# A change to a kernel

A Trainium2 kernel in Tile for eight cores. Each change is traced through the code before it is run; then its result is given, and at the end why.

## The inputs

From the reference program:

~~~python
kernel_name = 'mk_adaln_d1_jaxref_r8_a389e4'
~~~

The reference program's inputs, by name, type and shape, before any split over the cores:

~~~text
L0_attn_x: bfloat16 [16, 512, 128]
L0_attn_wq: bfloat16 [128, 128]
L0_attn_bq: bfloat16 [128]
L0_attn_wk: bfloat16 [128, 128]
L0_attn_bk: bfloat16 [128]
L0_attn_wv: bfloat16 [128, 128]
L0_attn_bv: bfloat16 [128]
L0_attn_wo: bfloat16 [128, 128]
L0_attn_bo: bfloat16 [128]
L0_ffn_gate_w: bfloat16 [8, 128]
L0_ffn_w1: bfloat16 [8, 128, 128]
L0_ffn_w2: bfloat16 [8, 128, 128]
L0_ffn_w3: bfloat16 [8, 128, 128]
L0_ffn_w1s: bfloat16 [1, 128, 128]
L0_ffn_w2s: bfloat16 [1, 128, 128]
L0_ffn_w3s: bfloat16 [1, 128, 128]
L0_c: bfloat16 [16, 128]
L0_wmod: bfloat16 [128, 768]
~~~

## The kernel

This version passes the check below.

~~~python
from contextlib import ExitStack
from concourse import bass_isa, mybir
import concourse.bass as bass
import concourse.tile as tile
from concourse.libnrt import ArmIdentity
from concourse.replica_groups import get_dma_mask_from_physical
F32 = mybir.dt.float32
BF16 = mybir.dt.bfloat16
ACTF = mybir.ActivationFunctionType
ALU = mybir.AluOpType
AX = mybir.AxisListType
ET = mybir.EngineType
PSUM = bass.MemoryType.PSUM
NB = 2
S = 512
D = 128
H = 16
NW = 8
PAD = 32
NE = 8
BIG = -1.0e30
L_HI, L_LO = 1.0e28, 1.0e-30
SHIFT = 40.0
EPS = 1e-5
SCALE = 8 ** -0.5
NC = 8
ARMS = 256
def _chip(k):
    a = ArmIdentity(k, n=ARMS)
    return [m for m in range(ARMS) if m // 128 == k // 128 and ArmIdentity(m, n=ARMS).pa.rid == a.pa.rid]
_ROUTES = {}
def _route(k, rank):
    if (k, rank) not in _ROUTES:
        src = ArmIdentity(k, n=ARMS).pa
        to = next(a.pa for a in (ArmIdentity(m, n=ARMS) for m in _chip(k)) if a.logical % NC == rank)
        _ROUTES[k, rank] = to, (get_dma_mask_from_physical(src.phys, to.phys) if src.phys != to.phys else 0)
    return _ROUTES[k, rank]
def input_shard_spec():
    c8 = ("core_a", "core_b", "hbm")
    return {"L0_attn_x": (c8, None, None), "L0_c": (c8, None)}
def kernel(tc, ins, outs):
    with ExitStack() as ctx:
        _body(ctx, tc, tc.nc, ins, outs[0])
def _body(ctx, tc, nc, ins, out):
    ent = ctx.enter_context
    cst = ent(tc.tile_pool(name="cst", bufs=1))
    wk = ent(tc.tile_pool(name="wk", bufs=2))
    sp = ent(tc.tile_pool(name="sp", bufs=2, space=PSUM))
    mp = ent(tc.tile_pool(name="mp", bufs=2, space=PSUM))
    pp = ent(tc.tile_pool(name="pp", bufs=2, space=PSUM))
    V, A, T, G = nc.vector, nc.scalar, nc.tensor, nc.gpsimd
    def ct(name, shape, dt=BF16):
        return cst.tile(shape, dt, name=name)
    x = ins["L0_attn_x"]
    xl0 = ct("xl0", [128, 4, D])
    xt = [ct(f"xt{b}", [128, 4, D]) for b in range(NB)]
    cc_ = ct("cc", [128, 2])
    cols = ct("cols", [128, 4])
    gwT = ct("gwT", [128, 8])
    wmod = ct("wmod", [128, 768])
    wsq = ct("wsq", [128, 4, 128])
    w1 = ct("w1", [128, NE + 1, 128])
    w2 = ct("w2", [128, NE + 1, 128])
    w3 = ct("w3", [128, NE + 1, 128])
    ident = ct("ident", [128, 128])
    sel = ct("sel", [128, 64])
    amask = ct("amask", [128, 3, 128])
    bmask = ct("bmask", [128, 8, 64])
    hmask = ct("hmask", [128, 8], F32)
    hmaskw = ct("hmaskw", [128, 8, 64])
    ones1 = ct("ones1", [1, 128])
    onesq = ct("onesq", [128, 128])
    zer = ct("zer", [128, 512])
    epst = ct("epst", [128, 1], F32)
    colf = ct("colf", [128, 4], F32)
    mod = ct("mod", [128, 6, 2], F32)
    gsc = ct("gsc", [128, 2, 2], F32)
    wT = ct("wT", [128, 4, 128])
    sc = ct("sc", [128, 2], F32)
    schi = ct("schi", [128, 2])
    sclo = ct("sclo", [128, 2])
    woG = [ct(f"woG{b}", [128, 128]) for b in range(NB)]
    w2G = [ct(f"w2G{b}", [128, NE + 1, 128]) for b in range(NB)]
    gbr = ct("gbr", [128, 2, 128])
    brow = [ct(f"brow{b}", [1, 128]) for b in range(NB)]
    hT = [ct(f"hT{b}", [128, S + 2 * PAD]) for b in range(NB)]
    kT = [ct(f"kT{b}", [128, S + 2 * PAD]) for b in range(NB)]
    q = [ct(f"q{b}", [128, S]) for b in range(NB)]
    qx = [ct(f"qx{b}", [128, NW, 8, 64]) for b in range(NB)]
    vt = [ct(f"vt{b}", [128, NW, 8, 18]) for b in range(NB)]
    onz = [ct(f"onz{i}", [128, 2, 8, 16]) for i in range(2)]
    rla = ct("rla", [128, NB, NW, 8], F32)
    oT = [ct(f"oT{b}", [128, S]) for b in range(NB)]
    y = [ct(f"y{b}", [128, 4, 128], F32) for b in range(NB)]
    h2T = [ct(f"h2T{b}", [128, 4, 128]) for b in range(NB)]
    gg = [ct(f"gg{b}", [128, 4, 2, 128]) for b in range(NB)]
    gT = [ct(f"gT{b}", [128, 2, 512]) for b in range(NB)]
    gbs = [ct(f"gbs{b}", [128, NE + 1, 512]) for b in range(NB)]
    xg = [ct(f"xg{b}", [128, NE + 1, 512]) for b in range(NB)]
    ob = [ct(f"ob{b}", [128, 4, 128]) for b in range(NB)]
    xh = {k: ct(f"xh{k}", [128, 4, 128]) for k in ("a0", "a1", "m0", "m1")}
    st = {k: ct(f"st{k}", [128, 4, 6], F32) for k in xh}
    mv = {k: ct(f"mv{k}", [128, 4, 2], F32) for k in xh}
    rs = {k: ct(f"rs{k}", [128, 4], F32) for k in xh}
    nm = {k: ct(f"nm{k}", [128, 4], F32) for k in xh}
    def dma(o, i):
        nc.sync.dma_start(out=o, in_=i)
    def loads():
        xa = x[0].rearrange("(j p) d -> p j d", p=128)
        dma(xl0[:, 0:2], xa[:, 0:2])
        dma(cc_[:], ins["L0_c"].rearrange("b d -> d b"))
        dma(wmod[:, 0:256], ins["L0_wmod"][:, 0:256])
        dma(xl0[:, 2:4], xa[:, 2:4])
        dma(wsq[:, 0, :], ins["L0_attn_wq"][:, :])
        dma(wsq[:, 1, :], ins["L0_attn_wk"][:, :])
        dma(cols[:, 0:1], ins["L0_attn_bq"].rearrange("(d o) -> d o", o=1))
        dma(cols[:, 1:2], ins["L0_attn_bk"].rearrange("(d o) -> d o", o=1))
        dma(wsq[:, 2, :], ins["L0_attn_wv"][:, :])
        dma(xt[1][:], x[1].rearrange("(p j) d -> p j d", j=4))
        dma(wmod[:, 256:768], ins["L0_wmod"][:, 256:768])
        dma(wsq[:, 3, :], ins["L0_attn_wo"][:, :])
        dma(cols[:, 2:3], ins["L0_attn_bv"].rearrange("(d o) -> d o", o=1))
        dma(cols[:, 3:4], ins["L0_attn_bo"].rearrange("(d o) -> d o", o=1))
        dma(xt[0][:], x[0].rearrange("(p j) d -> p j d", j=4))
        dma(gwT[:], ins["L0_ffn_gate_w"].rearrange("e d -> d e"))
        for t, n in ((w1, "w1"), (w3, "w3"), (w2, "w2")):
            dma(t[:, 0, :], ins["L0_ffn_" + n + "s"][0])
            dma(t[:, 1:9, :], ins["L0_ffn_" + n].rearrange("e d h -> d e h"))
    def consts1():
        V.memset(zer[:], 0.0)
        V.memset(epst[:], EPS)
        G.memset(ident[:], 0.0)
        G.affine_select(out=ident[:], in_=ident[:], pattern=[[-1, 128]], compare_op=ALU.not_equal,
                        fill=1.0, base=0, channel_multiplier=1)
        V.memset(ones1[:], 1.0)
        V.memset(onesq[:], 1.0)
        V.memset(amask[:, 1, :], SHIFT / SCALE / -BIG)
        V.tensor_tensor(sel[:], ident[:, 0:64], ident[:, 64:128], ALU.add)
        V.tensor_scalar(bmask[:], sel[:].unsqueeze(1).to_broadcast([128, 8, 64]), BIG, None, ALU.mult)
        for hb in (0, 64):
            am = amask[hb:hb + 64, 1, :]
            G.affine_select(out=am, in_=am, pattern=[[1, 128]], compare_op=ALU.is_ge,
                            fill=1.0, base=0, channel_multiplier=-1)
            G.affine_select(out=am, in_=am, pattern=[[-1, 128]], compare_op=ALU.is_ge,
                            fill=1.0, base=64, channel_multiplier=1)
        for t in (hT[0], kT[0]):
            G.memset(t[:, 0:PAD], 0.0)
            G.memset(t[:, PAD + S:], 0.0)
        G.tensor_copy(amask[:, 0, :], amask[:, 1, :])
        G.memset(amask[:, 0, 0:32], 1.0)
        G.tensor_copy(amask[:, 2, :], amask[:, 1, :])
        G.memset(amask[:, 2, 96:128], 1.0)
        for b in range(NB):
            G.memset(vt[b][:, :, :, 16:17], 1.0)
            V.memset(gg[b][:], 0.0)
        for t in onz:
            G.memset(t[:], 0.0)
        for t in (hT[1], kT[1]):
            G.memset(t[:, 0:PAD], 0.0)
            G.memset(t[:, PAD + S:], 0.0)
    def consts2():
        V.tensor_reduce(hmask[:], sel[:].rearrange("p (j d) -> p j d", d=8), AX.X, ALU.add)
        V.tensor_copy(hmaskw[:], hmask[:].unsqueeze(2).to_broadcast([128, 8, 64]))
    def bn(k, src, js):
        for j in js:
            V.bn_stats(st[k][:, j, :], src[:, j, :])
    def aggr(k, js):
        for j in js:
            V.bn_aggr(mv[k][:, j, :], st[k][:, j, :])
    def rstd(k, js):
        sl = slice(js[0], js[-1] + 1)
        A.activation(rs[k][:, sl], mv[k][:, sl, 1], ACTF.Ln, bias=epst[:])
        A.activation(rs[k][:, sl], rs[k][:, sl], ACTF.Exp, scale=-0.5)
    nwt = {}
    def newton(k):
        if k not in nwt:
            nwt[k] = [ct(f"{n}{k}", [128, 4], F32) for n in ("nu", "num", "ny", "nt")]
        u, um, yy, t = nwt[k]
        I32 = mybir.dt.int32
        out = [
            lambda: V.tensor_scalar(u[:], mv[k][:, :, 1], EPS, None, ALU.add),
            lambda: V.tensor_scalar(um[:], u[:], -0.5, None, ALU.mult),
            lambda: V.tensor_scalar(t[:].bitcast(I32), u[:].bitcast(I32), 1, None, ALU.logical_shift_right),
            lambda: V.tensor_scalar(yy[:].bitcast(I32), t[:].bitcast(I32), -1, 0x5f3759df, ALU.mult, ALU.add),
        ]
        for i in range(3):
            dst = rs[k] if i == 2 else yy
            out += [
                lambda: V.tensor_tensor(t[:], yy[:], yy[:], ALU.mult),
                lambda: V.tensor_tensor(t[:], t[:], um[:], ALU.mult),
                lambda dst=dst: V.scalar_tensor_tensor(dst[:], t[:], 1.5, yy[:], ALU.add, ALU.mult),
            ]
        return out
    def norm_v(k, src, js):
        for j in js:
            V.tensor_scalar(xh[k][:, j, :], src[:, j, :], mv[k][:, j, 0:1], rs[k][:, j:j + 1],
                            ALU.subtract, ALU.mult)
    def norm_g(k, src, js):
        sl = slice(js[0], js[-1] + 1)
        G.tensor_tensor(nm[k][:, sl], mv[k][:, sl, 0], rs[k][:, sl], ALU.mult)
        G.tensor_scalar(nm[k][:, sl], nm[k][:, sl], -1.0, None, ALU.mult)
        for j in js:
            G.tensor_scalar(xh[k][:, j, :], src[:, j, :], rs[k][:, j:j + 1], nm[k][:, j:j + 1],
                            ALU.mult, ALU.add)
    def xposes(k, js):
        ps = mp.tile([128, 4, 128], BF16, name="xhT", tag="m")
        for j in js:
            T.transpose(ps[:, j, :], xh[k][:, j, :], ident[:])
        return ps
    def silu_c1():
        A.activation(sc[:], cc_[:], ACTF.Exp, scale=-1.0)
        V.tensor_scalar(sc[:], sc[:], 1.0, None, ALU.add)
    def silu_c2():
        V.reciprocal(sc[:], sc[:])
    def silu_c3():
        V.tensor_tensor(schi[:], sc[:], cc_[:], ALU.mult)
    def silu_c4():
        V.tensor_tensor(sc[:], sc[:], cc_[:], ALU.mult)
    def silu_c5():
        V.tensor_tensor(sclo[:], sc[:], schi[:], ALU.subtract)
    mod2 = []
    fil = []
    def fill(n):
        if not fil:
            fil.append(pp.tile([128, 512], F32, name="fil", tag="po"))
        for _ in range(n):
            T.matmul(fil[0][:], lhsT=zer[:, 0:128], rhs=zer[:], start=True, stop=True)
    def mod_mm(blks, parts, pool, tag):
        ps = pool.tile([128, 6, 2], F32, name="mod_ps", tag=tag)
        for blk in blks:
            for k, s in enumerate(parts):
                T.matmul(ps[:, blk, :], lhsT=wmod[:, blk * 128:(blk + 1) * 128], rhs=s[:],
                         start=k == 0, stop=k == len(parts) - 1)
        return ps
    def qkv_half(h):
        cs = slice(PAD + 256 * h, PAD + 256 * h + 256)
        pq = mp.tile([128, 256], F32, name="pqh", tag="m")
        pk = mp.tile([128, 256], F32, name="pkh", tag="m")
        T.matmul(pk[:], lhsT=wT[:, 1, :], rhs=hT[0][:, cs], start=True, stop=True)
        T.matmul(pq[:], lhsT=wT[:, 0, :], rhs=hT[0][:, cs], start=True, stop=True)
        V.tensor_scalar(kT[0][:, cs], pk[:], colf[:, 1:2], None, ALU.add)
        A.activation(q[0][:, 256 * h:256 * h + 256], pq[:], ACTF.Identity, bias=colf[:, 0:1])
    def v_mm(b, w0, w1_):
        pv = mp.tile([128, 4, 8, 16], F32, name="pvp", tag="m")
        for w in range(w0, w1_):
            T.matmul(pv[:, w - w0], lhsT=hT[b][:, 64 * w:64 * w + 128], rhs=wT[:, 2, :], start=True, stop=True)
        return pv
    def qx_w(b, w, eng=V):
        eng.tensor_tensor(qx[b][:, w], q[b][:, 64 * w:64 * w + 64].unsqueeze(1).to_broadcast([128, 8, 64]),
                          hmaskw[:], ALU.mult)
    ptile, po_t = {}, {}
    def qk(g):
        b, w = divmod(g, NW)
        s = sp.tile([128, 2, 512], F32, name="s", tag="s")
        var = 0 if w == 0 else (2 if w == NW - 1 else 1)
        for gr in range(2):
            r = slice(64 * gr, 64 * gr + 64)
            T.matmul(s[:, gr, :], lhsT=kT[b][r, 64 * w:64 * w + 128], rhs=qx[b][r, w], start=True, stop=False)
        for gr in range(2):
            r = slice(64 * gr, 64 * gr + 64)
            T.matmul(s[:, gr, :], lhsT=amask[r, var, :], rhs=bmask[r], start=False, stop=True)
        return s
    def qk_exp(g):
        s = qk(g)
        p = wk.tile([128, 1024], BF16, name="p", tag="p", bufs=4)
        A.activation(p[:], s[:], ACTF.Exp, scale=SCALE)
        ptile[g] = p
    def slow_window(g):
        s = qk(g)
        sb = wk.tile([128, 1024], F32, name="slow_s", tag="slow_s", bufs=1)
        mx = wk.tile([128, 1024], F32, name="slow_m", tag="slow_m", bufs=1)
        V.tensor_copy(sb[:], s[:].rearrange("p g n -> p (g n)"))
        G.partition_all_reduce(mx[:], sb[:], 128, bass_isa.ReduceOp.max)
        V.tensor_tensor(sb[:], sb[:], mx[:], ALU.subtract)
        p = wk.tile([128, 1024], BF16, name="p", tag="p", bufs=4)
        A.activation(p[:], sb[:], ACTF.Exp, scale=SCALE)
        ptile[g] = p
    def pv(g):
        b, w = divmod(g, NW)
        if w % 2 == 0:
            po_t[g // 2] = pp.tile([128, 2, 8, 17], F32, name="po", tag="po")
        po = po_t[g // 2]
        for i in range(8):
            T.matmul(po[:, w % 2, i, :], lhsT=ptile[g][:, 128 * i:128 * i + 128], rhs=vt[b][:, w, i, 0:17],
                     start=True, stop=True)
    def onorm(pr):
        b, w2_ = divmod(pr, 4)
        po = po_t[pr]
        r_ = rla[:, b, 2 * w2_:2 * w2_ + 2, :]
        V.reciprocal(r_, po[:, :, :, 16])
        on = onz[pr % 2]
        for hh in range(2):
            r = slice(64 * hh, 64 * hh + 64)
            V.tensor_tensor(on[r, :, :, 8 * hh:8 * hh + 8], po[r, :, :, 8 * hh:8 * hh + 8],
                            r_[r].unsqueeze(3).to_broadcast([64, 2, 8, 8]), ALU.mult)
    def otr(pr):
        b, w2_ = divmod(pr, 4)
        pt = mp.tile([128, 2, 64], F32, name="pt", tag="m")
        for wi in range(2):
            T.matmul(pt[:, wi, :], lhsT=onz[pr % 2][:, wi], rhs=sel[:], start=True, stop=True)
        V.tensor_copy(oT[b][:, 128 * w2_:128 * w2_ + 128], pt[:])
    wog = ct("wog", [128, 2, 128])
    dg = ct("dg", [128, 2, 128])
    bg = ct("bg", [128, 2])
    ga_ = ct("gabs", [128, 2, 2], F32)
    def gates0():
        V.tensor_copy(mod[:, 2:6, :], mod2[0][:, 2:6, :])
        V.tensor_copy(colf[:, 2:4], cols[:, 2:4])
        G.tensor_scalar(mod[:, 4, :], mod[:, 4, :], 1.0, None, ALU.add)
        gv = mod[:].rearrange("p (a k) b -> p a k b", k=3)[:, :, 2, :]
        G.tensor_scalar(gsc[:], gv, 0.0, 2.0, ALU.is_ge, ALU.mult)
        G.tensor_scalar(gsc[:], gsc[:], -1.0, None, ALU.add)
        G.tensor_tensor(ga_[:], gv, gsc[:], ALU.mult)
        G.tensor_scalar(ga_[:], ga_[:], 0.25, None, ALU.max)
        G.tensor_tensor(gsc[:], gsc[:], ga_[:], ALU.mult)
        for b in range(NB):
            G.tensor_scalar(wog[:, b, :], wsq[:, 3, :], gsc[:, 0, b:b + 1], 0.0, ALU.mult, ALU.add)
        G.tensor_tensor(bg[:], gsc[:, 0, :], colf[:, 3:4].to_broadcast([128, 2]), ALU.mult)
    def gates_dg():
        for b in range(NB):
            G.tensor_scalar(dg[:, b, :], ident[:], gsc[:, 1, b:b + 1], 0.0, ALU.mult, ALU.add)
    def gates1():
        wps = mp.tile([128, 2, 128], BF16, name="wps", tag="m")
        for b in range(NB):
            T.transpose(wps[:, b, :], wog[:, b, :], ident[:])
        for b in range(NB):
            V.tensor_copy(woG[b][:], wps[:, b, :])
    def gates2():
        bps = mp.tile([1, 2, 128], F32, name="bps", tag="m")
        for b in range(NB):
            T.matmul(bps[:, b, :], lhsT=cols[:, 2:3], rhs=woG[b][:], start=True, stop=False)
            T.matmul(bps[:, b, :], lhsT=bg[:, b:b + 1], rhs=ident[:], start=False, stop=True)
        for b in range(NB):
            V.tensor_copy(brow[b][:], bps[:, b, :])
    def gates3():
        gps = mp.tile([128, 2, 128], F32, name="gps", tag="m")
        T.matmul(gps[:], lhsT=onesq[:], rhs=dg[:], start=True, stop=True)
        V.tensor_copy(gbr[:], gps[:])
    def w2g(b):
        G.tensor_tensor(w2G[b][:], w2[:], gbr[:, b, :].unsqueeze(1).to_broadcast([128, NE + 1, 128]), ALU.mult)
    def attn_out(b):
        py = mp.tile([128, 4, 128], F32, name="py", tag="m")
        oTv = oT[b][:].rearrange("d (p j) -> d j p", j=4)
        T.matmul(py[:], lhsT=ones1[:], rhs=brow[b][:].unsqueeze(1).to_broadcast([1, 4, 128]), start=True, stop=False,
                 skip_group_check=True)
        for j in range(4):
            T.matmul(py[:, j, :], lhsT=oTv[:, j, :], rhs=woG[b][:], start=False, stop=True, skip_group_check=True)
        V.tensor_tensor(y[b][:], py[:], xt[b][:], ALU.add)
    def h2(b, ps):
        A.activation(h2T[b][:], ps[:], ACTF.Identity, bias=mod[:, 3, b:b + 1], scale=mod[:, 4, b:b + 1])
    rt = {}
    for b in range(NB):
        rt[b] = [ct(f"{n}{b}", [128, 4, 8], F32) for n in ("lgs", "m8", "e", "se", "tanh")] + [ct(f"ss{b}", [128, 4], F32)]
    def route1(b):
        lg = mp.tile([128, 4, 8], F32, name="lg", tag="m")
        for j in range(4):
            T.matmul(lg[:, j, :], lhsT=h2T[b][:, j, :], rhs=gwT[:], start=True, stop=True)
        lgs, m8, e, se, t, ss = rt[b]
        V.tensor_copy(lgs[:], lg[:])
        for j in range(4):
            V.max(m8[:, j, :], lgs[:, j, :])
        V.tensor_tensor(e[:], lgs[:], m8[:, :, 0:1].to_broadcast([128, 4, 8]), ALU.subtract)
    def route2(b, tanh):
        lgs, m8, e, se, t, ss = rt[b]
        if not tanh:
            A.activation(e[:], e[:], ACTF.Exp)
        else:
            A.activation(t[:], e[:], ACTF.Tanh, scale=-0.5)
            V.tensor_scalar(e[:], t[:], -1.0, 1.0, ALU.mult, ALU.add)
            V.tensor_scalar(t[:], t[:], 1.0, None, ALU.add)
            V.reciprocal(t[:], t[:])
            V.tensor_tensor(e[:], e[:], t[:], ALU.mult)
        V.tensor_tensor(se[:], lgs[:], m8[:, :, 1:2].to_broadcast([128, 4, 8]), ALU.is_ge)
        V.tensor_reduce(ss[:], e[:], AX.X, ALU.add)
        V.tensor_tensor(se[:], se[:], e[:], ALU.mult)
        V.reciprocal(ss[:], ss[:])
        V.tensor_tensor(gg[b][:].rearrange("p j h (i c) -> p j h i c", c=32)[:, :, :, :, 0],
                        se[:].rearrange("p j (h i) -> p j h i", h=2),
                        ss[:].unsqueeze(2).unsqueeze(3).to_broadcast([128, 4, 2, 4]), ALU.mult)
    def gate_rows(b):
        gp = mp.tile([128, 2, 4, 128], BF16, name="gp", tag="m")
        for h in range(2):
            for j in range(4):
                T.transpose(gp[:, h, j, :], gg[b][:, j, h, :], ident[:])
        V.tensor_copy(gT[b][:], gp[:].rearrange("p h j d -> p h (j d)"))
    def gate_bc(b, e):
        h, i = divmod(e - 1, 4)
        G.partition_broadcast(gbs[b][:, e, :], gT[b][32 * i:32 * i + 1, h, :])
    def xg_sb(b, e):
        V.tensor_tensor(xg[b][:, e], h2T[b][:].rearrange("p j d -> p (j d)"), gbs[b][:, e], ALU.mult)
    def mk_xg(b, e):
        gb = mp.tile([128, 4, 128], BF16, name="gb", tag="m")
        for j in range(4):
            T.transpose(gb[:, j, :], gg[b][:, j, (e - 1) // 4, 32 * ((e - 1) % 4):32 * ((e - 1) % 4) + 1].to_broadcast([128, 128]), ident[:])
        V.tensor_tensor(xg[b][:, e].rearrange("p (j d) -> p j d", j=4), h2T[b][:], gb[:], ALU.mult)
    aps, sls, a3s = {}, {}, {}
    def up(u, evac):
        b, e = divmod(u, NE + 1)
        a = sp.tile([128, 2, 512], F32, name="a", tag="s")
        rhs = h2T[b][:].rearrange("p j d -> p (j d)") if e == 0 else xg[b][:, e]
        T.matmul(a[:, 0, :], lhsT=w1[:, e, :], rhs=rhs, start=True, stop=True)
        T.matmul(a[:, 1, :], lhsT=w3[:, e, :], rhs=rhs, start=True, stop=True)
        sl = wk.tile([128, 512], BF16, name="sl", tag="sl", bufs=3)
        A.activation(sl[:], a[:, 0, :], ACTF.Silu)
        a3 = a[:, 1, :]
        if evac:
            a3t = wk.tile([128, 512], BF16, name="a3", tag="a3", bufs=3)
            A.copy(a3t[:], a3)
            a3 = a3t[:]
        sls[u], a3s[u] = sl, a3
    acc = {}
    prs = {}
    def prod(u):
        if u not in prs:
            prs[u] = wk.tile([128, 512], BF16, name="pr", tag="pr", bufs=4)
        V.tensor_tensor(prs[u][:], a3s[u], sls[u][:], ALU.mult)
    def down(u):
        b, e = divmod(u, NE + 1)
        pr = prs[u]
        if e == 0 and b not in acc:
            acc[b] = pp.tile([128, 4, 128], F32, name="acc", tag="po")
        for j in range(4):
            T.matmul(acc[b][:, j, :], lhsT=pr[:, 128 * j:128 * j + 128], rhs=w2G[b][:, e, :],
                     start=(e == 0 and j == 0), stop=(e == NE), skip_group_check=True)
    def fin(b):
        V.tensor_tensor(ob[b][:], acc[b][:], y[b][:], ALU.add)
    every = [ct(f"every{b}", [128, NC, 512]) for b in range(NB)]
    ov = out.rearrange("(r b) (p j) d -> b p r (j d)", b=2, j=4)
    def send(cc, b):
        for arm in tc.SwitchCoreId([ET.Pool], n=ARMS):
            rank = arm.logical % NC
            if rank:
                to, mask = _route(int(arm), 0)
                cc.remote_dma(every[b][:, rank, :], ob[b][:].rearrange("p j d -> p (j d)"),
                              remote_sem=cc.sems[b], pid=to.pnc, routing_id=to.rid, dma_engine_mask=mask)
            else:
                if b == 0:
                    cc.wait_entry_barrier(synchronizes=[every[0][:], every[1][:]])
                total = sum(_route(k, 0)[1].bit_count() for k in _chip(int(arm)) if k != int(arm))
                cc.wait_inc(cc.sems[b], total, acquire=[every[b][:, 1:, :]])
        nc.sync.dma_start(out=ov[b][:, 0:1, :], in_=ob[b][:].rearrange("p (o j) d -> p o (j d)", o=1))
        nc.sync.dma_start(out=ov[b][:, 1:, :], in_=every[b][:, 1:, :])
    with tc.manual_schedule(engines={ET.PE, ET.Activation, ET.DVE, ET.Pool, ET.SP}):
        A.preload_act_table_set("natural_log_exp_and_others")
        loads()
        consts1()
        AJ, BJ = (0, 1), (2, 3)
        bn("a0", xl0, AJ)
        silu_c1()
        aggr("a0", AJ)
        silu_c2()
        rstd("a0", AJ)
        silu_c3()
        norm_v("a0", xl0, AJ)
        bn("a0", xl0, BJ)
        aggr("a0", BJ)
        fill(8)
        ps = mod_mm((0, 1), (schi,), mp, "m")
        V.tensor_scalar(mod[:, 1, :], ps[:, 1, :], 1.0, None, ALU.add)
        V.tensor_copy(mod[:, 0, :], ps[:, 0, :])
        xA = xposes("a0", AJ)
        wps = sp.tile([128, 4, 128], BF16, name="wT_ps", tag="s")
        for i in range(2):
            T.transpose(wps[:, i, :], wsq[:, i, :], ident[:])
        fill(4)
        rstd("a0", BJ)
        A.activation(hT[0][:, PAD:PAD + 256], xA[:, 0:2, :], ACTF.Identity, bias=mod[:, 0, 0:1], scale=mod[:, 1, 0:1])
        V.tensor_copy(wT[:, 0:2, :], wps[:, 0:2, :])
        V.tensor_copy(colf[:, 0:2], cols[:, 0:2])
        norm_v("a0", xl0, BJ)
        consts2()
        qkv_half(0)
        xB = xposes("a0", BJ)
        T.transpose(wps[:, 2, :], wsq[:, 2, :], ident[:])
        silu_c4()
        qx_w(0, 0)
        silu_c5()
        for j in range(4):
            V.bn_stats(st["a1"][:, j, :], xt[1][:, j, :])
        mod2.append(mod_mm((2, 3, 4, 5), (schi, sclo), pp, "po"))
        fill(4)
        A.activation(hT[0][:, PAD + 256:PAD + 512], xB[:, 2:4, :], ACTF.Identity, bias=mod[:, 0, 0:1], scale=mod[:, 1, 0:1])
        qk_exp(0)
        qx_w(0, 1)
        V.tensor_copy(wT[:, 2, :], wps[:, 2, :])
        gates0()
        aggr("a1", (0, 1, 2, 3))
        qkv_half(1)
        pva = v_mm(0, 0, 3)
        qk_exp(1)
        V.tensor_copy(vt[0][:, 0:3, :, 0:16], pva[:, 0:3])
        for w in range(4, 8):
            qx_w(0, w, G)
        gates_dg()
        for b in range(NB):
            G.memset(every[b][:].bitcast(F32), 0.0)
        qx_w(0, 3)
        pvb = v_mm(0, 3, 7)
        V.tensor_copy(vt[0][:, 3:7, :, 0:16], pvb[:])
        pvc = v_mm(0, 7, 8)
        V.tensor_copy(vt[0][:, 7, :, 0:16], pvc[:, 0])
        J4 = (0, 1, 2, 3)
        xs = {}
        def b1_hT():
            A.activation(hT[1][:, PAD:PAD + S].rearrange("d (p j) -> d j p", j=4), xs["a1"][:], ACTF.Identity,
                         bias=mod[:, 0, 1:2], scale=mod[:, 1, 1:2])
        def b1_q():
            pq = mp.tile([128, 512], F32, name="pq", tag="m")
            T.matmul(pq[:], lhsT=wT[:, 0, :], rhs=hT[1][:, PAD:PAD + S], start=True, stop=True)
            A.activation(q[1][:], pq[:], ACTF.Identity, bias=colf[:, 0:1])
        def b1_k():
            pk = mp.tile([128, 512], F32, name="pk", tag="m")
            T.matmul(pk[:], lhsT=wT[:, 1, :], rhs=hT[1][:, PAD:PAD + S], start=True, stop=True)
            V.tensor_scalar(kT[1][:, PAD:PAD + S], pk[:], colf[:, 1:2], None, ALU.add)
        def b1_v(i):
            pvx = v_mm(1, 4 * i, 4 * i + 4)
            A.copy(vt[1][:, 4 * i:4 * i + 4, :, 0:16], pvx[:])
        def xp(k):
            xs[k] = xposes(k, J4)
        def qx1():
            for w in range(2, 8):
                qx_w(1, w, G)
            qx_w(1, 0)
            qx_w(1, 1)
        def lnstat(k, src):
            bn(k, src, J4)
            aggr(k, J4)
        viol = ct("viol", [128, 4], F32)
        violb = ct("violb", [128, 1])
        flag = ct("flag", [1, 1], mybir.dt.int32)
        def guard_flag():
            V.tensor_reduce(viol[:, 0:1], rla[:], AX.XYZ, ALU.max)
            V.tensor_reduce(viol[:, 1:2], rla[:], AX.XYZ, ALU.min)
            V.tensor_scalar(viol[:, 2:3], viol[:, 0:1], L_HI, None, ALU.is_gt)
            V.scalar_tensor_tensor(violb[:], viol[:, 1:2], L_LO, viol[:, 2:3], ALU.is_lt, ALU.add)
            fp = mp.tile([1, 1], F32, name="fp", tag="m")
            T.matmul(fp[:], lhsT=violb[:], rhs=onesq[:, 0:1], start=True, stop=True)
            V.tensor_copy(flag[:], fp[:])
        mid = {
            0: [lambda: qx_w(0, 2)],
            6: [lambda: rstd("m0", J4), lambda: norm_v("m0", y[0], J4)],
            7: [lambda: h2(0, xs["m0"])],
        }
        extra = {
            0: [lambda: rstd("a1", J4), lambda: norm_v("a1", xt[1], J4)],
            1: [lambda: xp("a1"), b1_hT, gates1],
            2: [b1_q, b1_k, qx1, gates2],
            3: [lambda: b1_v(0), lambda: b1_v(1), gates3, lambda: w2g(0), lambda: w2g(1)],
            5: [lambda: attn_out(0), lambda: lnstat("m0", y[0])],
            6: [lambda: xp("m0")],
            7: [lambda: route1(0), lambda: route2(0, False)],
        }
        for i in range(9):
            if 0 < i < 8:
                qk_exp(2 * i)
            for f in mid.get(i, []):
                f()
            if i >= 2:
                otr(i - 2)
            if 0 < i < 8:
                qk_exp(2 * i + 1)
            if i >= 1:
                pv(2 * i - 2)
                pv(2 * i - 1)
                onorm(i - 1)
            for f in extra.get(i, []):
                f()
        cc = ctx.enter_context(tc.collective(replica_groups=[list(range(NC))],
                                             shared_outs=[every[0][:], every[1][:]], sems=2))
        NU = 2 * (NE + 1)
        EV = lambda u: u < 9 or u % 3 == 1
        def early_experts():
            up(0, EV(0))
            mk_xg(0, 1)
            prod(0)
            up(1, EV(1))
            mk_xg(0, 2)
        guard_flag()
        early_experts()
        otr(7)
        gate_rows(0)
        attn_out(1)
        prod(1)
        down(0)
        for e in range(3, 9):
            gate_bc(0, e)
        bad = nc.values_load(flag[0:1, 0:1], engines=[ET.PE, ET.Activation, ET.DVE, ET.Pool], min_val=0, max_val=512)
        with tc.If(bad > 0, preferred_fallthrough_block=False):
            for g in range(16):
                slow_window(g)
                pv(g)
                if g % 2:
                    onorm(g // 2)
                    otr(g // 2)
            attn_out(0)
            attn_out(1)
            lnstat("m0", y[0])
            for f in newton("m0"):
                f()
            norm_v("m0", y[0], J4)
            xp("m0")
            h2(0, xs["m0"])
            route1(0)
            route2(0, True)
            early_experts()
            gate_rows(0)
            prod(1)
            down(0)
            for e in range(3, 9):
                gate_bc(0, e)
        nt = newton("m1")
        lnstat("m1", y[1])
        work = {
            1: nt[0:7],
            2: nt[7:] + [lambda: norm_v("m1", y[1], J4)],
            3: [lambda: xp("m1")],
            4: [lambda: h2(1, xs["m1"]), lambda: route1(1)],
            5: [lambda: route2(1, True), lambda: gate_rows(1)] + [lambda e=e: gate_bc(1, e) for e in range(3, 9)],
        }
        xg_sb(0, 3)
        for u in range(1, NU + 1):
            if u + 1 < NU:
                up(u + 1, EV(u + 1))
            if u < NU:
                n = u + 3
                if n < NU and n % 9 != 0:
                    (mk_xg if n % 9 < 3 else xg_sb)(*divmod(n, 9))
                if u > 1:
                    prod(u)
            for f in work.get(u, []):
                f()
            if u > 1:
                down(u - 1)
            if u - 1 == 8:
                fin(0)
                send(cc, 0)
        fin(1)
        send(cc, 1)
~~~

## The check

Each version is built for the chip and then run in the instruction-level simulator with its race detector on. The run must end, and the outputs must be finite and agree with the reference within bounds. A version can fail by a data race, a semaphore race, a deadlock, NaN or inf, wrong values, a read of memory that it has not written, or a refusal by the build. The simulator fills memory that was never written with NaN and refuses most reads of bytes that still belong to an earlier tile. Tile gives a tile its slot at its first write; tiles of one tag take their slots in the order in which the code first writes them, while other ready work may be reordered; a deadlock over slots is found when the kernel is built.

## Change 1, to the kernel above

~~~diff
--- before.py
+++ after.py
@@ -46,8 +46,8 @@
     cst = ent(tc.tile_pool(name="cst", bufs=1))
     wk = ent(tc.tile_pool(name="wk", bufs=2))
     sp = ent(tc.tile_pool(name="sp", bufs=2, space=PSUM))
-    mp = ent(tc.tile_pool(name="mp", bufs=2, space=PSUM))
-    pp = ent(tc.tile_pool(name="pp", bufs=2, space=PSUM))
+    mp = ent(tc.tile_pool(name="mp", bufs=3, space=PSUM))
+    pp = ent(tc.tile_pool(name="pp", bufs=1, space=PSUM))
     V, A, T, G = nc.vector, nc.scalar, nc.tensor, nc.gpsimd
     def ct(name, shape, dt=BF16):
         return cst.tile(shape, dt, name=name)
@@ -219,12 +219,10 @@
     def silu_c5():
         V.tensor_tensor(sclo[:], sc[:], schi[:], ALU.subtract)
     mod2 = []
-    fil = []
     def fill(n):
-        if not fil:
-            fil.append(pp.tile([128, 512], F32, name="fil", tag="po"))
+        f = mp.tile([128, 512], F32, name="fil", tag="m")
         for _ in range(n):
-            T.matmul(fil[0][:], lhsT=zer[:, 0:128], rhs=zer[:], start=True, stop=True)
+            T.matmul(f[:], lhsT=zer[:, 0:128], rhs=zer[:], start=True, stop=True)
     def mod_mm(blks, parts, pool, tag):
         ps = pool.tile([128, 6, 2], F32, name="mod_ps", tag=tag)
         for blk in blks:
@@ -418,7 +416,8 @@
         b, e = divmod(u, NE + 1)
         pr = prs[u]
         if e == 0 and b not in acc:
-            acc[b] = pp.tile([128, 4, 128], F32, name="acc", tag="po")
+            acc[b] = (pp.tile([128, 4, 128], F32, name="acc", tag="po") if b == 0 else
+                      mp.tile([128, 4, 128], F32, name="acc", tag="m"))
         for j in range(4):
             T.matmul(acc[b][:, j, :], lhsT=pr[:, 128 * j:128 * j + 128], rhs=w2G[b][:, e, :],
                      start=(e == 0 and j == 0), stop=(e == NE), skip_group_check=True)
@@ -440,7 +439,7 @@
                 cc.wait_inc(cc.sems[b], total, acquire=[every[b][:, 1:, :]])
         nc.sync.dma_start(out=ov[b][:, 0:1, :], in_=ob[b][:].rearrange("p (o j) d -> p o (j d)", o=1))
         nc.sync.dma_start(out=ov[b][:, 1:, :], in_=every[b][:, 1:, :])
-    with tc.manual_schedule(engines={ET.PE, ET.Activation, ET.DVE, ET.Pool, ET.SP}):
+    with tc.manual_schedule(engines={ET.Pool, ET.SP}):
         A.preload_act_table_set("natural_log_exp_and_others")
         loads()
         consts1()
@@ -477,7 +476,7 @@
         silu_c5()
         for j in range(4):
             V.bn_stats(st["a1"][:, j, :], xt[1][:, j, :])
-        mod2.append(mod_mm((2, 3, 4, 5), (schi, sclo), pp, "po"))
+        mod2.append(mod_mm((2, 3, 4, 5), (schi, sclo), mp, "m"))
         fill(4)
         A.activation(hT[0][:, PAD + 256:PAD + 512], xB[:, 2:4, :], ACTF.Identity, bias=mod[:, 0, 0:1], scale=mod[:, 1, 0:1])
         qk_exp(0)
@@ -548,7 +547,8 @@
             3: [lambda: b1_v(0), lambda: b1_v(1), gates3, lambda: w2g(0), lambda: w2g(1)],
             5: [lambda: attn_out(0), lambda: lnstat("m0", y[0])],
             6: [lambda: xp("m0")],
-            7: [lambda: route1(0), lambda: route2(0, False)],
+            7: [lambda: route1(0)],
+            8: [lambda: onorm(7), lambda: route2(0, False)],
         }
         for i in range(9):
             if 0 < i < 8:
@@ -562,7 +562,8 @@
             if i >= 1:
                 pv(2 * i - 2)
                 pv(2 * i - 1)
-                onorm(i - 1)
+                if i < 8:
+                    onorm(i - 1)
             for f in extra.get(i, []):
                 f()
         cc = ctx.enter_context(tc.collective(replica_groups=[list(range(NC))],
@@ -581,9 +582,7 @@
         gate_rows(0)
         attn_out(1)
         prod(1)
-        down(0)
-        for e in range(3, 9):
-            gate_bc(0, e)
+        fill(6)
         bad = nc.values_load(flag[0:1, 0:1], engines=[ET.PE, ET.Activation, ET.DVE, ET.Pool], min_val=0, max_val=512)
         with tc.If(bad > 0, preferred_fallthrough_block=False):
             for g in range(16):
@@ -605,9 +604,9 @@
             early_experts()
             gate_rows(0)
             prod(1)
-            down(0)
-            for e in range(3, 9):
-                gate_bc(0, e)
+        down(0)
+        for e in range(3, 9):
+            gate_bc(0, e)
         nt = newton("m1")
         lnstat("m1", y[1])
         work = {
~~~

### Trace

1. The diff in order.
 - `mp` goes from 2 to 3 buffers and `pp` from 2 to 1 (PSUM, tags "m" and "po").
 - `fill` takes a fresh "m" tile on each call instead of one lasting "po" tile.
 - `acc[1]` moves from "po" to "m"; `acc[0]` stays in "po".
 - `manual_schedule` keeps only Pool and SP, so PE, Activation and DVE are ordered by Tile.
 - The second `mod_ps` moves to "m".
 - `onorm(7)` and `route2(0, False)` move to `extra[8]`.
 - Before the `If`, `down(0)` and the six `gate_bc` calls become `fill(6)`. Their copy inside the `If` moves out behind it, to run on both paths.

2. Banks. `sp` tiles are [128,2,512] F32, 4096 bytes, two banks, times 2 = 4. `mp` has 3 × 1 = 3: its largest tiles, such as `fil`, `acc`, `py` and the BF16 `gp` [128,2,4,128], are 2048 bytes. `pp` is 1: `po` is 2·8·17·4 = 1088 bytes, `acc` 2048. The total is 8, which the Trainium skill's PSUM page gives as the number per partition. It fits exactly.

3. "m" slots at the head. First writes run `fil`(8), `mod_ps`(0,1), xA, `fil`(4), pk, pq, xB, second `mod_ps`, `fil`(4), then `qkv_half(1)`. Slot by slot: fil→0, mod_ps→1, xA→2, fil→0, pk→1 after the two DVE reads of `ps`, pq→2 after the Activation read of xA, xB→0, mod2→1 after `kT` is evacuated, fil→2 after `q` is evacuated.
 Could the live tiles xB, mod2 and fil jam the next pk? `fil` has no reader, so it is free when its matmuls end. xB is read by the Activation to `hT[0]`, and mod2 by `V.tensor_copy(mod[:, 2:6, :], mod2[0][:, 2:6, :])`. Neither needs a later "m" tile. No cycle.

4. "po" with one slot. i=1: `pv(0)`, `pv(1)`, `onorm(0)`. i=2: `pv(2)` needs the slot, released after `onorm(0)` has read `po`. `onorm(2)` at i=3 rewrites `onz[0]`, whose reader `otr(0)` came at i=2. At i=7, `onorm(6)` ends the seventh tile. At i=8, `pv(14)` and `pv(15)` write pair 7, the guard `if i < 8` skips `onorm`, and `extra[8]` begins with `onorm(7)`. The next owner of the slot is `acc[0]`, or the first `po` of the slow path. Every `onorm` depends on its own `pv` pair and, from `onorm(2)` on, an earlier `otr`, and each such wait ends.

5. Does `guard_flag` still read a complete `rla`? The loop runs `range(9)`, so `extra[8]` executes and the reciprocal of pair 7 comes before `guard_flag()` in the code. All of `rla` is written.

6. The `If`. Had `acc[0]` been opened before it, the slow path's eight `po` tiles would have met a held single slot. `down(0)` now follows the `If`, so on the slow path each `po` is released by its `onorm(g // 2)`, and `acc[0]` comes after. On the fast path the slot is free since `onorm(7)`.
 `down(0)` reads `prs[0]`: written by `prod(0)` before the `If`, and rewritten in the same tile on the slow path because `if u not in prs` keeps it. `prod(1)` likewise runs on both paths. `sls` and `a3s` entries 0 and 1 are rebound to tiles made inside the `If`, but behind it the first `prod` is `prod(2)` at u=2, whose `up(2)` runs at u=1. No tile of the skipped branch is read.

7. `gate_bc(0, e)` reads `gT[0]`, written by `gate_rows(0)` before the `If` and again inside it. `xg_sb(0, 3)` follows the six broadcasts, so `gbs[0][:, 3]` has been written. `fill(6)` reads `zer`, set by memset, and writes a tile nobody reads.

8. `acc[1]` in "m". Its first write is `down(9)`, at u=10. Other late "m" tiles: xp("m1") at u=3, `lg` at u=4, `gp` at u=5, and `gb` where n = u+3 is 10 or 11, so u=7 and u=8. At u=16 and later, n ≥ NU = 18 fails the `n < NU` test, and n=12..17 use `xg_sb`. Nothing asks for "m" after `acc[1]`. `fin(0)` at u=9 reads `acc[0]` in the other pool.

9. Freed engines: can reordering damage accumulation? The skill's PSUM page says that a `first_mm` matmul clears the bits of the whole bank on its quadrants. Exposed tiles are the score tile `s` of `qk` (start with `kT`, continue with `amask`), the second `mod_ps` (start with `schi`, continue with `sclo`, four blocks), `bps` (two groups), `py` and `acc`.
 Suppose block 3's start were hoisted before block 2's `sclo` matmul: block 2 would lose its `schi` part. Tile's rule is dependency tracking at bank level, with two TensorE instructions in a bank held in queue order, so code order inside one bank stays. Timing points the same way: `wmod[:, 256:768]` is a late load, queued behind `xt[1]`, while `sclo` is a short Activation and DVE chain from `cc_`. For `acc`, j=0 to 3 become ready together and j=0 comes first in the code. For `bps`, `bg` is the Pool instruction right after `wog`, while `woG` still needs a transpose and a copy.

10. Other hidden state. ScalarE functions missing from the active table would give garbage, but the skill's ScalarE page says that a compiler pass puts a load before each activation needing one. DVE work here carries its data through tiles, and Tile generates the semaphores for them.

11. Remaining rotations. "p" has 4: at i=2, p4 waits for `pv(0)`, earlier in the code. "s" has 2: `up(u+1)` is written with `a[u]` possibly still held for `prod(u)` where `EV` is false, and `up(u+2)` comes after `prod(u)` one trip later. `wT_ps` is released by `V.tensor_copy(wT[:, 2, :], wps[:, 2, :])`, with the other slot serving `qk(0)`. "pr" has 4: `prs[0]` ends at `down(0)`, before `prod(2)`.

12. Send path. Pool and SP stay in program order; `ob[b]` is written by `fin(b)` through a tracked tile, and the barrier, increments and `wait_inc` are unchanged.

13. Weighing. Every slot rotation ends, all reads have writers on both branches, and the banks total eight. The riskiest change is Tile's ordering of the two-part accumulation in `mod_ps`; it is closed by bank-level queue order. Some doubt stays over the scheduler's freedom across three engines. The forecast is a pass.

Verdict before the run: it passes the check (chance of passing: 80 in 100).

### Result

The version passed the check.

## Why change 1 passed

A near version deadlocked:

~~~text
concourse.bass_interp.DeadlockException: Deadlock detected!
Tile po_907 (needed by I-908, InstMatmult from kernel.py::282) is waiting for a slot of tag 'po' (without tag= or offset=, a tile's tag is its name) of pool 'pp' (bufs=1); all of that tag's slots are held by acc_869.
Tile slow_s_1017 (needed by I-1019, InstTensorCopy from kernel.py::270) is waiting for a slot of tag 'slow_s' (without tag= or offset=, a tile's tag is its name) of pool 'wk' (bufs=1); all of that tag's slots are held by slow_s_996.
[cut]
~~~

From that version to this one:

~~~diff
--- before.py
+++ after.py
@@ -583,5 +583,4 @@
         attn_out(1)
         prod(1)
-        down(0)
         fill(6)
         bad = nc.values_load(flag[0:1, 0:1], engines=[ET.PE, ET.Activation, ET.DVE, ET.Pool], min_val=0, max_val=512)
@@ -606,5 +605,5 @@
             gate_rows(0)
             prod(1)
-            down(0)
+        down(0)
         for e in range(3, 9):
             gate_bc(0, e)
~~~

The easiest place to break is the single "po" slot that `pp` now has. `acc[0]` takes it at its first write in `down(0)` and keeps it until `fin(0)`, after the `If`. The slow branch writes a new `po` tile every second `pv(g)` and needs the same slot.

Hence `down(0)` stands after the `If`. On the fast path `onorm(7)` has read the last `po` by then. On the slow path each `po` is released by `onorm(g // 2)`, so all eight pass through one slot and `acc[0]` comes last.

The near version calls `down(0)` before the branch and again inside it. Its message says `po_907` waits for the slot "held by acc_869". The holder's last read, `fin(0)`, lies beyond the branch that waits. The second line, `slow_s_1017` behind `slow_s_996`, is likely a knock-on of the stalled windows.

The rule, from the message and the given checker rule: a tile holds its slot from first write to last access, and the build refuses a cycle. The earlier kernel also ran `down(0)` before the `If`; there `bufs=2` left a second slot for `po`. The near version yields no program for a chip.

The trace in hindsight. The forecast was right. Step 6 decided it: it says that, had `acc[0]` been opened before the `If`, the slow path's `po` tiles would have met "a held single slot", which the near version's message confirms. Step 8 sets one bound late by one: n = u + 3 reaches 18 at u=15, not first at u=16; this is harmless, since no "m" tile is asked for at u=15 either way. The bank total of eight, the slot rotation, `down(9)` at u=10 and the `gb` tiles at u=7 and 8 recount correctly. Step 9 rested on Tile's dependency tracking at bank level, which keeps code order inside one bank of a tile, and step 13's claim that the ordering "is closed by bank-level queue order" rests on the same rule. The pass settles that the order emitted in this build gave outputs within the check's bounds in the simulator. It does not show a rule, and a chip was not run.

To carry over. When a PSUM pool shrinks to one slot, look for a tile whose first write precedes an `If` and whose last read follows it, and check whether any branch takes a tile of the same tag.
